# Keep the channel sums of four images in PSUM across all units, flush the other twelve through three banks, and double-buffer the weights

A Trainium2 kernel in raw Bass, reviewed for correctness before it was run.

## The reference

~~~python
import numpy as np
import jax
import jax.numpy as jnp
def _softmax(x, axis=-1):
    return jax.nn.softmax(x, axis=axis)
def _gelu(x):
    return jax.nn.gelu(x, approximate=True)
def _silu(x):
    return jax.nn.silu(x)
def _sigmoid(x):
    return jax.nn.sigmoid(x)
def _layernorm(x, axis=-1, eps=1e-5):
    m = jnp.mean(x, axis=axis, keepdims=True)
    v = jnp.var(x, axis=axis, keepdims=True)
    return (x - m) / jnp.sqrt(v + eps)
def _scatter_add(tgt, idx, src, axis=0):
    return tgt.at[idx].add(src)
def _segment_sum(src, seg, n):
    return jax.ops.segment_sum(src, seg, n)
kernel_name = 'mk_conv_preact_d1_conv_nchw64_3bdc3f'
def setup_inputs(seed: int = 0):
    np.random.seed(seed)
    _w = jnp.asarray
    def _rec_inputs():
        import jax
        import jax.numpy as jnp
        _gk = jax.random.key(seed)
        x = -7.791e-05 + 0.5477 * jax.random.normal(jax.random.fold_in(_gk, 1), (16, 64, 256, 256), jnp.float32)
        return x
    x = _rec_inputs()
    def _L0_conv_setup():
        import jax, jax.numpy as jnp
        import numpy as np
        EPS = 0.001
        key = jax.random.key(seed)
        k1, k2 = jax.random.split(key)
        B, C, W, H = (16, 64, 256, 256)
        x = jax.random.normal(k1, (B, C, W, H), dtype=jnp.float32)
        keep = (jax.random.uniform(k2, (B, W, H)) < 0.3).astype(jnp.float32)
        x = x * keep[:, None, :, :]
        return {'x': x}
    _L0_conv_all = _L0_conv_setup()
    _L0_conv_in = {k: v for k, v in _L0_conv_all.items() if k in ()}
    del _L0_conv_all
    return {
        "x": x,
    }
def reference(x):
    import jax
    import jax.numpy as jnp
    def _L0_conv_ref(x):
        import jax, jax.numpy as jnp
        import numpy as np
        EPS = 0.001
        B, C, W, H = x.shape
        x1 = x.sum(axis=1)
        m = x1 != 0
        mf = m.astype(x.dtype)
        n = mf.sum(axis=(1, 2))
        Nmax = n.max()
        pad = Nmax - n
        total = (B * Nmax).astype(x.dtype)
        x00 = x[:, :, 0, 0]
        sum_c = jnp.einsum('bcwh,bwh->c', x, mf) + jnp.einsum('bc,b->c', x00, pad)
        mean = sum_c / total
        d = x - mean[None, :, None, None]
        var = (jnp.einsum('bcwh,bwh->c', d * d, mf) + jnp.einsum('bc,b->c', (x00 - mean[None, :]) ** 2, pad)) / total
        inv = 1.0 / jnp.sqrt(var + EPS)
        xn = x * inv[None, :, None, None]
        out = jnp.where(m[:, None, :, :], xn, x)
        has_pad = (pad > 0)[:, None]
        out = out.at[:, :, 0, 0].set(jnp.where(has_pad, x00 * inv[None, :], out[:, :, 0, 0]))
        return out
    def _gn(v, G=32, eps=1e-5):
        B_, C_, H_, W_ = v.shape
        g = v.reshape(B_, G, C_ // G, H_, W_)
        m = jnp.mean(g, axis=(2, 3, 4), keepdims=True)
        s = jnp.var(g, axis=(2, 3, 4), keepdims=True)
        return ((g - m) / jnp.sqrt(s + eps)).reshape(v.shape)
    def _ln_c(v, eps=1e-6):
        m = jnp.mean(v, axis=1, keepdims=True)
        s = jnp.var(v, axis=1, keepdims=True)
        return (v - m) / jnp.sqrt(s + eps)
    def _ln_t(v, eps=1e-5):
        m = jnp.mean(v, axis=-1, keepdims=True)
        s = jnp.var(v, axis=-1, keepdims=True)
        return (v - m) / jnp.sqrt(s + eps)
    def _to_tokens(v):
        B_, C_, H_, W_ = v.shape
        return v.reshape(B_, C_, H_ * W_).transpose(0, 2, 1)
    def _from_tokens(t, like):
        B_, C_, H_, W_ = like.shape
        return t.transpose(0, 2, 1).reshape(B_, C_, H_, W_)
    x = x + _L0_conv_ref(_gn(x))
    return x
_drawn_inputs = setup_inputs
def setup_inputs(seed=0):
    import zlib
    import numpy as np
    out = dict(_drawn_inputs(seed))
    spreads = {}
    factors = {}
    for name, (base, spread) in spreads.items():
        noise = np.random.default_rng([zlib.crc32(name.encode()), seed]).standard_normal(out[name].shape)
        drawn = base * np.exp(spread * noise) if base else spread * noise
        out[name] = jnp.asarray(drawn.astype(out[name].dtype))
    for name, factor in factors.items():
        out[name] = (out[name] * factor).astype(out[name].dtype)
    return out
~~~

## The kernel before

This version passed the check below.

~~~python
from contextlib import ExitStack
import concourse.bass as bass
from concourse import mybir
ALU = mybir.AluOpType
ACT = mybir.ActivationFunctionType
F32 = mybir.dt.float32
U8 = mybir.dt.uint8
I32 = mybir.dt.int32
AX_X = mybir.AxisListType.X
P = 128
GROUPS = 32
GN_EPS = 1e-5
BN_EPS = 1e-3
BLK = 512
HALVES = 2
TILE_IMAGES = 4
RING = 10
FLUSH_BANKS = 7
WEIGHT_PARTS = 4
TRIPLE = 3
def norm_conv_kernel(nc: bass.Bass, x: bass.AP, out: bass.AP):
    B, C, W, H = x.shape
    UNITS = GROUPS
    UNIT_C = C // GROUPS
    ROWS = P // UNIT_C
    N = W * H // ROWS
    BLOCKS = N // BLK
    UNIT_TILES = B // TILE_IMAGES
    TILES = UNITS * UNIT_TILES
    TILE_N = TILE_IMAGES * N
    TILE_BLOCKS = TILE_IMAGES * BLOCKS
    UNIT_BLOCKS = B * BLOCKS
    BLOCK_STATS = 2 * TRIPLE
    FOLDS = 2 * BLOCKS
    FOLD_N = BLK // 2
    assert UNIT_C == 2 and BLOCKS == 2 and ROWS * BLOCKS == P and RING * TILE_N == 10 * 4096
    WEIGHED = B // WEIGHT_PARTS
    SMALLS = 4
    HALF_UNIT = 0.5
    LAST = UNITS - 1
    ADDS_BEFORE = {8: (0, 1, 2, 3, 4), 10: (5,), 12: (6,), 14: (7,), 16: (8, 9, 10), 18: (11,), 20: (12,), 22: (13,), 24: (14, 15)}
    APART = TILE_IMAGES
    def sum_order(u):
        return list(range(B)) if u < LAST else list(range(APART, B)) + list(range(APART))
    x_rows, out_rows = (t.rearrange("b c w h -> b (c w h)").rearrange("b (u p n) -> u p b n", u=UNITS, p=P) for t in (x, out))
    ctx = ExitStack()
    with ctx:
        def sb(name, shape, dt=F32):
            return ctx.enter_context(nc.sbuf_tensor(name, shape, dt))
        def psum(name, shape):
            return ctx.enter_context(nc.psum_tensor(name, shape, F32))
        def sem(name):
            return ctx.enter_context(nc.semaphore(name))
        slots = sb("slots", [P, RING * TILE_N])
        weights = sb("weights", [P, B, ROWS])
        sums = sb("sums", [P, B, BLK])
        stats = sb("stats", [P, 2, UNIT_BLOCKS * BLOCK_STATS])
        group_mean = sb("group_mean", [P, UNITS * B])
        group_rstd = sb("group_rstd", [P, UNITS * B])
        group_bias = sb("group_bias", [P, 2, B])
        out_scale = sb("out_scale", [P, 2, B])
        out_bias = sb("out_bias", [P, 2, B])
        dev = sb("dev", [P, B, FOLDS])
        spread = sb("spread", [P, B, FOLDS])
        by_image = sb("by_image", [P, 6, B])
        var, std, half, guess, newton, rstd_square = (by_image[:, i, :] for i in range(6))
        col = sb("col", [P, 11])
        (z_sum, shifted_sum, var_sum, bn_std, bn_half, bn_guess, bn_newton, bn_inv, n_max, inv_total, bn_mean_col) = (
            col[:, i:i + 1] for i in range(11))
        eps = sb("eps", [P, 2])
        group_avg = sb("group_avg", [P, P])
        chan_avg = sb("chan_avg", [P, P])
        pair_sum = sb("pair_sum", [P, ROWS])
        minus_pair_sum = sb("minus_pair_sum", [P, ROWS])
        unit_matrix = slots[:, (RING - 1) * TILE_N:(RING - 1) * TILE_N + P]
        n_part = sb("n_part", [P, B])
        n_row = sb("n_row", [P, 1])[:, :]
        left_out = sb("left_out", [1, 1], I32)
        HALF = B // HALVES * N
        tile_x, tile_a, tile_b, held, tile_y = (slots[:, i * HALF:(i + 1) * HALF] for i in range(5))
        mask = held[:, 0:HALF // 2].bitcast(U8).rearrange("p (a n) -> p a n", a=HALVES)
        APART_TILE, NOT_ZERO_TILE = TILES - RING, TILES - RING + 1
        not_zero = slots[:, NOT_ZERO_TILE % RING * TILE_N:NOT_ZERO_TILE % RING * TILE_N + B * BLK // 4].bitcast(U8).rearrange(
            "p (k n) -> p k n", k=B)
        first_g = held[:, 6144:6144 + UNITS * B]
        first_work = held[:, 6656:6656 + UNITS * B]
        tile_sums = held[:, 7168:7168 + UNITS * HALVES]
        by_unit = held[:, 7232:7232 + 10 * UNITS].rearrange("p (i t) -> p i t", i=10)
        (total, from_pad, bn_mean, bn_var, all_std, all_half, all_guess, all_newton, all_inv, both) = (
            by_unit[:, i, :] for i in range(10))
        few = held[:, 7680:7680 + 3 * B + 1]
        pad, has_pad, n_image, first_row = few[:, 0:B], few[:, B:2 * B], few[:, 2 * B:3 * B], few[:, 3 * B:3 * B + 1]
        flush = [psum(f"flush{i}", [P, BLK]) for i in range(FLUSH_BANKS)]
        small_ps = psum("small_ps", [P, BLK])
        mean_ps, var_ps = (small_ps[:, i * B * FOLDS:(i + 1) * B * FOLDS] for i in range(2))
        bn_mean_ps, bn_var_ps, count_ps = (small_ps[:, 128 + i:129 + i] for i in range(3))
        consts_ready = sem("consts_ready")
        matrices_ready = sem("matrices_ready")
        loaded = [sem(f"loaded{i}") for i in range(RING)]
        stored = [sem(f"stored{i}") for i in range(RING)]
        summed = sem("summed")
        dve_step = sem("dve_step")
        small_in = sem("small_in")
        small_out = sem("small_out")
        sqrt_in = sem("sqrt_in")
        sqrt_out = sem("sqrt_out")
        rstd_ready = sem("rstd_ready")
        scale_ready = sem("scale_ready")
        weights_ready = sem("weights_ready")
        image_summed = sem("image_summed")
        added = sem("added")
        out_ready = sem("out_ready")
        flag_ready = sem("flag_ready")
        last_loaded = [sem(f"last_loaded{i}") for i in range(TILE_IMAGES)]
        last_stored = sem("last_stored")
        mask_given = sem("mask_given")
        mask_spread = sem("mask_spread")
        tile_loaded = sem("tile_loaded")
        tile_step = sem("tile_step")
        tile_used = sem("tile_used")
        tile_out = sem("tile_out")
        tile_stored = sem("tile_stored")
        CONSTS, MATRICES = 8, 2
        HALF_IMAGES = B // HALVES
        SUM_STEPS, SQUARE_STEPS, OUT_STEPS = 3, 4, 5
        MASK_MOVES = UNIT_C * BLOCKS
        GENERAL_TILES = UNITS * HALVES
        def in_ring(j):
            at = j % RING * TILE_N
            return slots[:, at:at + TILE_N].rearrange("p (i n) -> p i n", i=TILE_IMAGES)
        def in_dram(rows, j):
            i = j % UNIT_TILES * TILE_IMAGES
            return rows[j // UNIT_TILES, :, i:i + TILE_IMAGES, :]
        def image_in_ring(u, i):
            return in_ring(u * UNIT_TILES + i // TILE_IMAGES)[:, i % TILE_IMAGES, :]
        def triples(u):
            return stats[:, u % 2, :].rearrange("p (i f t) -> p i f t", i=B, t=TRIPLE)
        def out_in_ring(u, i):
            return in_ring(APART_TILE)[:, i, :] if u == LAST and i < APART else image_in_ring(u, i)
        def wait_for_sum(engine, u, i):
            engine.wait_ge(image_summed, (u * B + sum_order(u).index(i) + 1) * BLOCKS)
        def added_with(u, i):
            return u * B + sum_order(u).index(i) + 1
        def wait_for_all_stores(engine):
            for j in range(TILES - RING, TILES - UNIT_TILES):
                engine.wait_ge(stored[j % RING], 16 * (j // RING + 1))
            engine.wait_ge(last_stored, 16 * B)
        block = ctx.enter_context(nc.Block())
        @block.sync
        def _(sp):
            for j in range(TILES):
                if j == RING - 1:
                    sp.wait_ge(matrices_ready, MATRICES)
                if j >= RING:
                    sp.wait_ge(stored[j % RING], 16 * (j // RING))
                if j < TILES - 1:
                    sp.dma_start(in_ring(j), in_dram(x_rows, j)).then_inc(loaded[j % RING], 16)
                else:
                    for i in range(TILE_IMAGES):
                        sp.dma_start(in_ring(j)[:, i, :], in_dram(x_rows, j)[:, i, :]).then_inc(last_loaded[i], 16)
            for i in range(B):
                sp.wait_ge(out_ready, LAST * B + i + 1)
                sp.dma_start(out_rows[LAST, :, i, :], out_in_ring(LAST, i)).then_inc(last_stored, 16)
            sp.wait_ge(flag_ready, 1)
            any_left_out = sp.value_load(left_out[0:1, 0:1], min_val=0, max_val=B * W * H)
            wait_for_all_stores(sp)
            with sp.If(any_left_out > 0):
                sp.wait_ge(mask_given, 1)
                for c in range(UNIT_C):
                    for k in range(BLOCKS):
                        into = mask[c * ROWS:(c + 1) * ROWS, :, :].rearrange("p a (i k n) -> p (a i) k n", k=BLOCKS, n=BLK)
                        sp.dma_start(into[:, :, k, :], not_zero[k * ROWS:(k + 1) * ROWS, :, :]).then_inc(mask_spread, 16)
                def half_in_dram(rows, u, a):
                    return rows[bass.ds(u, 1), :, a * HALF_IMAGES:(a + 1) * HALF_IMAGES, :].rearrange("o p i n -> (o p) i n")
                def on_chip(v):
                    return v.rearrange("p (i n) -> p i n", i=HALF_IMAGES)
                for sweep in range(2):
                    with sp.Fori(0, UNITS) as u:
                        for a in range(HALVES):
                            sp.wait_ge(tile_used, u * HALVES + (sweep * GENERAL_TILES + a + 1))
                            sp.dma_start(on_chip(tile_x), half_in_dram(x_rows, u, a)).then_inc(tile_loaded, 16)
                sp.sem_inc(tile_stored, 16)
                with sp.Fori(0, UNITS) as u:
                    for a in range(HALVES):
                        sp.wait_ge(tile_used, u * HALVES + (2 * GENERAL_TILES + a + 1))
                        sp.dma_start(on_chip(tile_x), half_in_dram(x_rows, u, a)).then_inc(tile_loaded, 16)
                        sp.wait_ge(tile_out, u * HALVES + (a + 1))
                        sp.dma_start(half_in_dram(out_rows, u, a), on_chip(tile_y)).then_inc(tile_stored, 16)
                sp.wait_ge(tile_stored, (GENERAL_TILES + 1) * 16)
            sp.nop()
        @block.gpsimd
        def _(pool):
            pool.memset(unit_matrix, HALF_UNIT).then_inc(consts_ready, 1)
            pool.memset(group_avg[:, :], 1.0 / (P * FOLDS)).then_inc(consts_ready, 1)
            pool.memset(chan_avg[:, :], 0.0).then_inc(consts_ready, 1)
            pool.memset(eps[:, 0:1], GN_EPS).then_inc(consts_ready, 1)
            pool.memset(eps[:, 1:2], BN_EPS).then_inc(consts_ready, 1)
            pool.wait_ge(consts_ready, 5)
            pool.affine_select(out=unit_matrix, in_=unit_matrix, compare_op=ALU.is_equal, fill=0.0, base=0,
                               pattern=[[-1, P]], channel_multiplier=1).then_inc(consts_ready, 1)
            for c in range(UNIT_C):
                rows = slice(c * ROWS, (c + 1) * ROWS)
                pool.wait_ge(consts_ready, 6 + c)
                pool.memset(chan_avg[rows, rows], 1.0 / (ROWS * B * FOLDS)).then_inc(consts_ready, 1)
            pool.wait_ge(consts_ready, CONSTS)
            pool.wait_ge(matrices_ready, MATRICES)
            for u in range(UNITS):
                pool.wait_ge(rstd_ready, u + 1)
                matrix = pair_sum if u < LAST else minus_pair_sum
                for first in sorted(range(0, B, WEIGHED), key=sum_order(u).index):
                    if u:
                        wait_for_sum(pool, u - 1, max(range(first, first + WEIGHED), key=sum_order(u - 1).index))
                    at = u * B + first
                    pool.tensor_tensor(weights[:, first:first + WEIGHED, :],
                                       matrix[:, :].unsqueeze(1).to_broadcast([P, WEIGHED, ROWS]),
                                       group_rstd[:, at:at + WEIGHED].unsqueeze(2).to_broadcast([P, WEIGHED, ROWS]),
                                       ALU.mult).then_inc(weights_ready, 1)
            pool.nop()
        @block.scalar
        def _(act):
            act.wait_ge(consts_ready, CONSTS)
            nc.scalar.activation(bn_std, eps[:, 0:1], ACT.Sqrt).then_inc(sqrt_out, 1)
            def put_out(u, i):
                nc.scalar.activation(out_in_ring(u, i), image_in_ring(u, i), ACT.Identity, bias=out_bias[:, u % 2, i:i + 1],
                                     scale=out_scale[:, u % 2, i:i + 1]).then_inc(out_ready, 1)
            def store(u, t):
                j = u * UNIT_TILES + t
                act.wait_ge(out_ready, (j + 1) * TILE_IMAGES)
                act.dma_start(in_dram(out_rows, j), in_ring(j)).then_inc(stored[j % RING], 16)
            for u in range(UNITS):
                act.wait_ge(sqrt_in, u + 1)
                nc.scalar.activation(std, var, ACT.Sqrt, bias=eps[:, 0:1]).then_inc(sqrt_out, 1)
                act.wait_ge(small_out, u * SMALLS + 4)
                nc.scalar.activation(bn_std, bn_var_ps, ACT.Sqrt, bias=eps[:, 1:2]).then_inc(sqrt_out, 1)
                act.wait_ge(scale_ready, (u + 1) * 2)
                for i in range(B):
                    if u == LAST and i == 0:
                        act.wait_ge(stored[APART_TILE % RING], 16 * (APART_TILE // RING + 1))
                    if u < LAST or i >= APART:
                        wait_for_sum(act, u, i)
                    put_out(u, i)
                    if u < LAST and i and i % TILE_IMAGES == 0:
                        store(u, i // TILE_IMAGES - 1)
                if u < LAST:
                    store(u, UNIT_TILES - 1)
            act.wait_ge(flag_ready, 1)
            any_left_out = act.value_load(left_out[0:1, 0:1], min_val=0, max_val=B * W * H)
            with act.If(any_left_out > 0):
                act.wait_ge(sqrt_in, UNITS + 1)
                nc.scalar.activation(all_std, bn_var, ACT.Sqrt).then_inc(sqrt_out, 1)
            act.nop()
        @block.tensor
        def _(pe):
            def small(n, out_, lhsT, rhs, start=True, stop=True):
                pe.wait_ge(small_in, n)
                nc.tensor.matmul(out_, lhsT, rhs, start=start, stop=stop).then_inc(small_out, 1)
            pe.wait_ge(consts_ready, CONSTS)
            pe.wait_ge(matrices_ready, MATRICES)
            def statistics(u):
                small(u * SMALLS + 1, mean_ps, group_avg[:, :], triples(u)[:, :, :, 1])
                small(u * SMALLS + 2, var_ps, group_avg[:, :], spread[:, :, :])
                small(u * SMALLS + 3, bn_mean_ps, chan_avg[:, :], z_sum)
                pe.wait_ge(small_in, u * SMALLS + 4)
                nc.tensor.matmul(bn_var_ps, chan_avg[:, :], var_sum, start=True, stop=False)
                nc.tensor.matmul(bn_var_ps, chan_avg[:, :], shifted_sum, start=False, stop=True).then_inc(small_out, 1)
            def channel_sums(u):
                for at, i in enumerate(sum_order(u)):
                    m = u * B + at
                    bank = flush[m % FLUSH_BANKS]
                    pe.wait_ge(weights_ready, u * WEIGHT_PARTS + at // WEIGHED + 1)
                    if m >= FLUSH_BANKS:
                        pe.wait_ge(added, m + 1 - FLUSH_BANKS)
                    for k in range(BLOCKS):
                        nc.tensor.matmul(bank[k * ROWS:(k + 1) * ROWS, :], weights[:, i, :],
                                         image_in_ring(u, i)[:, k * BLK:(k + 1) * BLK],
                                         start=True, stop=True).then_inc(image_summed, 1)
            for u in range(UNITS):
                statistics(u)
                channel_sums(u)
            small(UNITS * SMALLS + 1, count_ps, group_avg[:, :], n_row)
            pe.wait_ge(flag_ready, 1)
            any_left_out = pe.value_load(left_out[0:1, 0:1], min_val=0, max_val=B * W * H)
            with pe.If(any_left_out > 0):
                small(UNITS * SMALLS + 2, small_ps[:, 0:B], group_avg[:, :], n_part[:, :])
                small(UNITS * SMALLS + 3, small_ps[:, 64:64 + UNITS], chan_avg[:, :], total)
                small(UNITS * SMALLS + 4, small_ps[:, 128:128 + UNITS], chan_avg[:, :], total)
            pe.nop()
        @block.vector
        def _(dve):
            V = nc.vector
            steps = [0]
            def note(ins):
                steps[0] += 1
                ins.then_inc(dve_step, 1)
                return steps[0]
            def link(ins):
                note(ins)
                dve.wait_ge(dve_step, steps[0])
            def product_with_sum(out_, a, b, total_, scale=1.0):
                return V.scalar_tensor_tensor(out=out_, in0=a, scalar=scale, in1=b, op0=ALU.mult, op1=ALU.mult, accum_out=total_)
            def over_folds(v):
                return v.unsqueeze(2).to_broadcast([P, B, FOLDS])
            dve.wait_ge(consts_ready, CONSTS)
            V.tensor_tensor(pair_sum[:, :], unit_matrix[:, 0:ROWS], unit_matrix[:, ROWS:P], ALU.add).then_inc(matrices_ready, 1)
            dve.wait_ge(matrices_ready, 1)
            V.tensor_scalar(minus_pair_sum[:, :], pair_sum[:, :], -1.0, None, ALU.mult).then_inc(matrices_ready, 1)
            def block_stats(u, k):
                j = u * UNIT_TILES + k // TILE_BLOCKS
                if j == TILES - 1 and k % BLOCKS == 0:
                    dve.wait_ge(last_loaded[k % TILE_BLOCKS // BLOCKS], 16)
                elif k % TILE_BLOCKS == 0:
                    dve.wait_ge(loaded[j % RING], 16 * (j // RING + 1))
                source = in_ring(j).rearrange("p i n -> p (i n)")[:, k % TILE_BLOCKS * BLK:(k % TILE_BLOCKS + 1) * BLK]
                last = V.bn_stats(stats[:, u % 2, k * BLOCK_STATS:(k + 1) * BLOCK_STATS], source)
                if k == UNIT_BLOCKS - 1:
                    last.then_inc(summed, 1)
            def add_sums(u, i):
                bank, share = flush[(added_with(u, i) - 1) % FLUSH_BANKS][:, :], group_bias[:, u % 2, i:i + 1]
                wait_for_sum(dve, u, i)
                if u == 0:
                    V.tensor_scalar(sums[:, i, :], bank, share, None, ALU.add).then_inc(added, 1)
                else:
                    dve.wait_ge(added, added_with(u - 1, i))
                    V.scalar_tensor_tensor(out=sums[:, i, :], in0=bank, scalar=share, in1=sums[:, i, :],
                                           op0=ALU.add, op1=ALU.add).then_inc(added, 1)
            def statistics(u, meanwhile):
                at = slice(u * B, (u + 1) * B)
                mean, rstd, bias = group_mean[:, at], group_rstd[:, at], group_bias[:, u % 2, :]
                means, squares = triples(u)[:, :, :, 1], triples(u)[:, :, :, 2]
                dve.wait_ge(summed, u + 1)
                dve.sem_inc(small_in, 1)
                meanwhile(1)
                dve.wait_ge(small_out, u * SMALLS + 1)
                link(V.tensor_reduce(mean, mean_ps.rearrange("p (i f) -> p i f", f=FOLDS), AX_X, ALU.add))
                link(V.tensor_tensor(dev[:, :, :], means, over_folds(mean), ALU.subtract))
                link(V.tensor_tensor(spread[:, :, :], dev[:, :, :], dev[:, :, :], ALU.mult))
                V.scalar_tensor_tensor(out=spread[:, :, :], in0=squares, scalar=1.0 / FOLD_N, in1=spread[:, :, :],
                                       op0=ALU.mult, op1=ALU.add).then_inc(small_in, 1)
                meanwhile(1)
                dve.wait_ge(small_out, u * SMALLS + 2)
                V.tensor_reduce(var, var_ps.rearrange("p (i f) -> p i f", f=FOLDS), AX_X, ALU.add).then_inc(sqrt_in, 1)
                dve.wait_ge(sqrt_in, u + 1)
                had_half = note(V.tensor_scalar(half, var, GN_EPS, -0.5, ALU.add, ALU.mult))
                meanwhile(1)
                dve.wait_ge(sqrt_out, 2 * u + 2)
                link(V.reciprocal(guess, std))
                link(V.tensor_tensor(newton, guess, guess, ALU.mult))
                dve.wait_ge(dve_step, had_half)
                link(V.tensor_tensor(newton, newton, half, ALU.mult))
                link(V.scalar_tensor_tensor(out=rstd, in0=newton, scalar=1.5, in1=guess, op0=ALU.add, op1=ALU.mult))
                product_with_sum(dev[:, :, :], dev[:, :, :], over_folds(rstd), z_sum).then_inc(small_in, 1)
                V.scalar_tensor_tensor(out=bias, in0=mean, scalar=-1.0, in1=rstd, op0=ALU.mult,
                                       op1=ALU.mult).then_inc(rstd_ready, 1)
                link(V.tensor_tensor(rstd_square, rstd, rstd, ALU.mult))
                link(product_with_sum(spread[:, :, :], squares, over_folds(rstd_square), var_sum, 1.0 / FOLD_N))
                meanwhile(1)
                dve.wait_ge(small_in, u * SMALLS + 3)
                dve.wait_ge(small_out, u * SMALLS + 3)
                link(V.tensor_scalar(dev[:, :, :], dev[:, :, :], bn_mean_ps, None, ALU.subtract))
                product_with_sum(spread[:, :, :], dev[:, :, :], dev[:, :, :], shifted_sum).then_inc(small_in, 1)
                meanwhile(2)
                dve.wait_ge(sqrt_out, 2 * u + 3)
                note(V.reciprocal(bn_guess, bn_std))
                link(V.tensor_scalar(bn_half, bn_var_ps, BN_EPS, -0.5, ALU.add, ALU.mult))
                link(V.tensor_scalar(bn_newton, bn_half, bn_guess, bn_guess, ALU.mult, ALU.mult))
                dve.wait_ge(rstd_ready, u + 1)
                link(V.tensor_scalar(bn_inv, bn_newton, 1.5, bn_guess, ALU.add, ALU.mult))
                V.tensor_scalar(out_scale[:, u % 2, :], rstd, bn_inv, 1.0, ALU.mult, ALU.add).then_inc(scale_ready, 1)
                V.tensor_scalar(out_bias[:, u % 2, :], bias, bn_inv, None, ALU.mult).then_inc(scale_ready, 1)
            AHEAD = 6
            for u in range(UNITS):
                for k in range(AHEAD if u else 0, UNIT_BLOCKS):
                    if u:
                        for i in ADDS_BEFORE.get(k, ()):
                            add_sums(u - 1, i)
                    block_stats(u, k)
                ahead = [0]
                def meanwhile(n):
                    if u + 1 < UNITS:
                        for k in range(ahead[0], ahead[0] + n):
                            block_stats(u + 1, k)
                    ahead[0] += n
                statistics(u, meanwhile)
                assert ahead[0] == AHEAD
            def count(i):
                wait_for_sum(dve, LAST, i)
                bank = flush[(added_with(LAST, i) - 1) % FLUSH_BANKS][:, :]
                dve.wait_ge(added, added_with(LAST - 1, i))
                V.scalar_tensor_tensor(out=not_zero[:, i, :], in0=bank, scalar=group_bias[:, LAST % 2, i:i + 1],
                                       in1=sums[:, i, :], op0=ALU.subtract, op1=ALU.not_equal,
                                       accum_out=n_part[:, i:i + 1]).then_inc(added, 1)
            dve.wait_ge(stored[NOT_ZERO_TILE % RING], 16 * (NOT_ZERO_TILE // RING + 1))
            for i in sum_order(LAST):
                count(i)
            dve.wait_ge(added, UNITS * B)
            V.tensor_reduce(n_row, n_part[:, :], AX_X, ALU.add).then_inc(small_in, 1)
            dve.wait_ge(small_out, UNITS * SMALLS + 1)
            V.tensor_scalar(left_out[0:1, 0:1], count_ps[0:1, :], -float(P * FOLDS), float(B * W * H),
                            ALU.mult, ALU.add).then_inc(flag_ready, 1)
            def general():
                wait_for_all_stores(dve)
                dve.sem_inc(mask_given, 1)
                link(V.memset(first_row, 0.0))
                for c in range(UNIT_C):
                    link(V.memset(first_row[c * ROWS:c * ROWS + 1, :], 1.0))
                dve.sem_inc(small_in, 1)
                dve.wait_ge(small_out, UNITS * SMALLS + 2)
                link(V.tensor_scalar(n_image, small_ps[:, 0:B], float(P * FOLDS), None, ALU.mult))
                link(V.tensor_reduce(n_max, n_image, AX_X, ALU.max))
                link(V.tensor_scalar(pad, n_image, -1.0, n_max, ALU.mult, ALU.add))
                link(V.tensor_scalar(has_pad, pad, 0.0, first_row, ALU.is_gt, ALU.mult))
                link(V.tensor_scalar(pad, pad, first_row, None, ALU.mult))
                link(V.tensor_scalar(inv_total, n_max, float(B), 1.0, ALU.mult, ALU.max))
                link(V.reciprocal(inv_total, inv_total))
                dve.wait_ge(mask_spread, 16 * MASK_MOVES)
                def then(k, ins):
                    ins.then_inc(tile_step, 1)
                    dve.wait_ge(tile_step, k)
                def column(table, u, a):
                    return table[:, bass.ds(u * HALVES + a, 1)]
                def tile_g(sweep, u, a, k):
                    dve.wait_ge(tile_loaded, u * (HALVES * 16) + (sweep * GENERAL_TILES + a + 1) * 16)
                    for i in range(HALF_IMAGES):
                        at = bass.ds(u * B + (a * HALF_IMAGES + i), 1)
                        last = V.tensor_scalar(tile_a[:, i * N:(i + 1) * N], tile_x[:, i * N:(i + 1) * N], group_mean[:, at],
                                               group_rstd[:, at], ALU.subtract, ALU.mult)
                    then(k, last)
                def images_of(v):
                    return v.rearrange("p (u i) -> p u i", i=B)
                def over_units(v):
                    return v.unsqueeze(1).to_broadcast([P, UNITS, B])
                def over_batch(first):
                    link(V.tensor_tensor(images_of(first_work), images_of(first), over_units(pad), ALU.mult))
                    link(V.tensor_reduce(from_pad, images_of(first_work), AX_X, ALU.add))
                    halves = tile_sums.rearrange("p (u a) -> p u a", a=HALVES)
                    link(V.tensor_tensor(both, halves[:, :, 0], halves[:, :, 1], ALU.add))
                    link(V.tensor_tensor(total, both, from_pad, ALU.add))
                    dve.sem_inc(small_in, 1)
                dve.sem_inc(tile_used, 1)
                with dve.Fori(0, UNITS) as u:
                    for a in range(HALVES):
                        k = u * (HALVES * SUM_STEPS) + a * SUM_STEPS
                        tile_g(0, u, a, k + 1)
                        then(k + 2, V.tensor_copy(first_g[:, bass.ds(u * B + a * HALF_IMAGES, HALF_IMAGES)],
                                                  tile_a.rearrange("p (i n) -> p i n", n=N)[:, :, 0]))
                        then(k + 3, V.scalar_tensor_tensor(out=tile_b, in0=tile_a, scalar=1.0, in1=mask[:, a, :], op0=ALU.mult,
                                                           op1=ALU.mult, accum_out=column(tile_sums, u, a)))
                        dve.sem_inc(tile_used, 1)
                over_batch(first_g)
                dve.wait_ge(small_out, UNITS * SMALLS + 3)
                link(V.tensor_scalar(bn_mean, small_ps[:, 64:64 + UNITS], float(ROWS * B * FOLDS), inv_total, ALU.mult, ALU.mult))
                BEFORE = GENERAL_TILES * SUM_STEPS
                with dve.Fori(0, UNITS) as u:
                    for a in range(HALVES):
                        k = u * (HALVES * SQUARE_STEPS) + (a * SQUARE_STEPS + BEFORE)
                        tile_g(1, u, a, k + 1)
                        then(k + 2, V.tensor_scalar(tile_b, tile_a, bn_mean[:, bass.ds(u, 1)], None, ALU.subtract))
                        then(k + 3, V.tensor_tensor(tile_a, tile_b, mask[:, a, :], ALU.mult))
                        then(k + 4, V.scalar_tensor_tensor(out=tile_b, in0=tile_a, scalar=1.0, in1=tile_a, op0=ALU.mult,
                                                           op1=ALU.mult, accum_out=column(tile_sums, u, a)))
                        dve.sem_inc(tile_used, 1)
                link(V.tensor_tensor(images_of(first_g), images_of(first_g), bn_mean.unsqueeze(2).to_broadcast([P, UNITS, B]),
                                     ALU.subtract))
                link(V.tensor_tensor(first_g, first_g, first_g, ALU.mult))
                over_batch(first_g)
                dve.wait_ge(small_out, UNITS * SMALLS + 4)
                link(V.tensor_scalar(bn_var, small_ps[:, 128:128 + UNITS], float(ROWS * B * FOLDS), inv_total, ALU.mult, ALU.mult))
                link(V.tensor_scalar(bn_var, bn_var, BN_EPS, None, ALU.add))
                dve.sem_inc(sqrt_in, 1)
                dve.wait_ge(sqrt_out, 2 * UNITS + 2)
                link(V.reciprocal(all_guess, all_std))
                link(V.tensor_tensor(all_newton, all_guess, all_guess, ALU.mult))
                link(V.tensor_tensor(all_newton, all_newton, bn_var, ALU.mult))
                link(V.tensor_scalar(all_newton, all_newton, -0.5, 1.5, ALU.mult, ALU.add))
                link(V.tensor_tensor(all_inv, all_newton, all_guess, ALU.mult))
                firsts = mask.rearrange("p a (i n) -> p (a i) n", n=N)[:, :, 0]
                link(V.tensor_tensor(firsts, firsts, has_pad, ALU.max))
                BEFORE += GENERAL_TILES * SQUARE_STEPS
                with dve.Fori(0, UNITS) as u:
                    for a in range(HALVES):
                        k = u * (HALVES * OUT_STEPS) + (a * OUT_STEPS + BEFORE)
                        tile_g(2, u, a, k + 1)
                        then(k + 2, V.tensor_scalar(tile_b, mask[:, a, :], -1.0, 1.0, ALU.mult, ALU.add))
                        dve.wait_ge(tile_stored, u * (HALVES * 16) + (a + 1) * 16)
                        then(k + 3, V.scalar_tensor_tensor(out=tile_y, in0=mask[:, a, :], scalar=all_inv[:, bass.ds(u, 1)],
                                                           in1=tile_b, op0=ALU.mult, op1=ALU.add))
                        then(k + 4, V.tensor_tensor(tile_b, tile_a, tile_y, ALU.mult))
                        then(k + 5, V.tensor_tensor(tile_y, tile_b, tile_x, ALU.add))
                        dve.sem_inc(tile_used, 1)
                        dve.sem_inc(tile_out, 1)
            dve.wait_ge(flag_ready, 1)
            any_left_out = dve.value_load(left_out[0:1, 0:1], min_val=0, max_val=B * W * H)
            with dve.If(any_left_out > 0):
                general()
            dve.nop()
def kernel(x):
    import numpy as _np
    import concourse.bacc as _bacc
    from concourse.bass_utils import run_bass_kernel_spmd as _run
    nc = _bacc.Bacc("TRN2", target_bir_lowering=False, num_devices=1)
    a = _np.ascontiguousarray(x)
    x_dram = nc.dram_tensor("in_x_dram", a.shape, mybir.dt.from_np(a.dtype), kind="ExternalInput").ap()
    out_dram = nc.dram_tensor("out_0_dram", a.shape, F32, kind="ExternalOutput").ap()
    norm_conv_kernel(nc, x_dram, out_dram)
    r = _run(nc, [{"in_x_dram": a}], core_ids=[0])
    return r.results[0]["out_0_dram"]
~~~

## The change

The change cuts VectorE work. For every fourth image the channel sum now stays in its own PSUM bank and TensorE accumulates it over all 32 units, so VectorE no longer adds that image's sum each unit. The mean share of these images, formerly added by VectorE, becomes a second matmul of the same weights against a broadcast `minus_mean` column. The other twelve images still go through flush banks, now three, and the weights get two buffers.

~~~diff
--- before.py
+++ after.py
@@ -14,10 +14,10 @@
 BLK = 512
 HALVES = 2
 TILE_IMAGES = 4
 RING = 10
-FLUSH_BANKS = 7
-WEIGHT_PARTS = 4
+FLUSH_BANKS = 3
+KEPT_BANKS = 4
 TRIPLE = 3
 def norm_conv_kernel(nc: bass.Bass, x: bass.AP, out: bass.AP):
     B, C, W, H = x.shape
     UNITS = GROUPS
@@ -33,16 +33,22 @@
     BLOCK_STATS = 2 * TRIPLE
     FOLDS = 2 * BLOCKS
     FOLD_N = BLK // 2
     assert UNIT_C == 2 and BLOCKS == 2 and ROWS * BLOCKS == P and RING * TILE_N == 10 * 4096
-    WEIGHED = B // WEIGHT_PARTS
+    EVERY = B // KEPT_BANKS
+    kept = [i for i in range(B) if i % EVERY == EVERY - 1]
+    flushed = [i for i in range(B) if i not in kept]
+    ADDS = len(flushed)
     SMALLS = 4
+    WEIGHT_PARTS = B // EVERY
     HALF_UNIT = 0.5
     LAST = UNITS - 1
-    ADDS_BEFORE = {8: (0, 1, 2, 3, 4), 10: (5,), 12: (6,), 14: (7,), 16: (8, 9, 10), 18: (11,), 20: (12,), 22: (13,), 24: (14, 15)}
+    ADDS_BEFORE = {8: (0, 1, 2), 10: (3,), 12: (4,), 14: (5,), 16: (6, 7), 18: (8,), 20: (9,), 22: (10,), 24: (11,)}
     APART = TILE_IMAGES
     def sum_order(u):
         return list(range(B)) if u < LAST else list(range(APART, B)) + list(range(APART))
+    def flush_order(u):
+        return [i for i in sum_order(u) if i in flushed]
     x_rows, out_rows = (t.rearrange("b c w h -> b (c w h)").rearrange("b (u p n) -> u p b n", u=UNITS, p=P) for t in (x, out))
     ctx = ExitStack()
     with ctx:
         def sb(name, shape, dt=F32):
@@ -51,10 +57,10 @@
             return ctx.enter_context(nc.psum_tensor(name, shape, F32))
         def sem(name):
             return ctx.enter_context(nc.semaphore(name))
         slots = sb("slots", [P, RING * TILE_N])
-        weights = sb("weights", [P, B, ROWS])
-        sums = sb("sums", [P, B, BLK])
+        weights = sb("weights", [P, 2, B, ROWS])
+        sums = sb("sums", [P, ADDS, BLK])
         stats = sb("stats", [P, 2, UNIT_BLOCKS * BLOCK_STATS])
         group_mean = sb("group_mean", [P, UNITS * B])
         group_rstd = sb("group_rstd", [P, UNITS * B])
         group_bias = sb("group_bias", [P, 2, B])
@@ -70,8 +76,9 @@
         eps = sb("eps", [P, 2])
         group_avg = sb("group_avg", [P, P])
         chan_avg = sb("chan_avg", [P, P])
         pair_sum = sb("pair_sum", [P, ROWS])
+        minus_mean = sb("minus_mean", [P, 2, B])
         minus_pair_sum = sb("minus_pair_sum", [P, ROWS])
         unit_matrix = slots[:, (RING - 1) * TILE_N:(RING - 1) * TILE_N + P]
         n_part = sb("n_part", [P, B])
         n_row = sb("n_row", [P, 1])[:, :]
@@ -90,8 +97,9 @@
             by_unit[:, i, :] for i in range(10))
         few = held[:, 7680:7680 + 3 * B + 1]
         pad, has_pad, n_image, first_row = few[:, 0:B], few[:, B:2 * B], few[:, 2 * B:3 * B], few[:, 3 * B:3 * B + 1]
         flush = [psum(f"flush{i}", [P, BLK]) for i in range(FLUSH_BANKS)]
+        stay = [psum(f"stay{i}", [P, BLK]) for i in range(KEPT_BANKS)]
         small_ps = psum("small_ps", [P, BLK])
         mean_ps, var_ps = (small_ps[:, i * B * FOLDS:(i + 1) * B * FOLDS] for i in range(2))
         bn_mean_ps, bn_var_ps, count_ps = (small_ps[:, 128 + i:129 + i] for i in range(3))
         consts_ready = sem("consts_ready")
@@ -109,8 +117,9 @@
         weights_ready = sem("weights_ready")
         image_summed = sem("image_summed")
         added = sem("added")
         out_ready = sem("out_ready")
+        counted = sem("counted")
         flag_ready = sem("flag_ready")
         last_loaded = [sem(f"last_loaded{i}") for i in range(TILE_IMAGES)]
         last_stored = sem("last_stored")
         mask_given = sem("mask_given")
@@ -139,9 +148,9 @@
             return in_ring(APART_TILE)[:, i, :] if u == LAST and i < APART else image_in_ring(u, i)
         def wait_for_sum(engine, u, i):
             engine.wait_ge(image_summed, (u * B + sum_order(u).index(i) + 1) * BLOCKS)
         def added_with(u, i):
-            return u * B + sum_order(u).index(i) + 1
+            return u * ADDS + flush_order(u).index(i) + 1
         def wait_for_all_stores(engine):
             for j in range(TILES - RING, TILES - UNIT_TILES):
                 engine.wait_ge(stored[j % RING], 16 * (j // RING + 1))
             engine.wait_ge(last_stored, 16 * B)
@@ -203,19 +212,23 @@
                 pool.wait_ge(consts_ready, 6 + c)
                 pool.memset(chan_avg[rows, rows], 1.0 / (ROWS * B * FOLDS)).then_inc(consts_ready, 1)
             pool.wait_ge(consts_ready, CONSTS)
             pool.wait_ge(matrices_ready, MATRICES)
+            def weigh(u, first, n, matrix):
+                at = u * B + first
+                return pool.tensor_tensor(weights[:, u % 2, first:first + n, :], matrix.unsqueeze(1).to_broadcast([P, n, ROWS]),
+                                          group_rstd[:, at:at + n].unsqueeze(2).to_broadcast([P, n, ROWS]), ALU.mult)
             for u in range(UNITS):
                 pool.wait_ge(rstd_ready, u + 1)
-                matrix = pair_sum if u < LAST else minus_pair_sum
-                for first in sorted(range(0, B, WEIGHED), key=sum_order(u).index):
-                    if u:
-                        wait_for_sum(pool, u - 1, max(range(first, first + WEIGHED), key=sum_order(u - 1).index))
-                    at = u * B + first
-                    pool.tensor_tensor(weights[:, first:first + WEIGHED, :],
-                                       matrix[:, :].unsqueeze(1).to_broadcast([P, WEIGHED, ROWS]),
-                                       group_rstd[:, at:at + WEIGHED].unsqueeze(2).to_broadcast([P, WEIGHED, ROWS]),
-                                       ALU.mult).then_inc(weights_ready, 1)
+                if u >= 2:
+                    wait_for_sum(pool, u - 2, B - 1)
+                parts = [list(range(w * EVERY, (w + 1) * EVERY)) for w in range(WEIGHT_PARTS)]
+                for part in sorted(parts, key=lambda part: sum_order(u).index(part[0])):
+                    if u < LAST:
+                        weigh(u, part[0], EVERY, pair_sum[:, :]).then_inc(weights_ready, 1)
+                    else:
+                        weigh(u, part[0], EVERY - 1, minus_pair_sum[:, :]).then_inc(weights_ready, 1)
+                        weigh(u, part[-1], 1, pair_sum[:, :]).then_inc(weights_ready, 1)
             pool.nop()
         @block.scalar
         def _(act):
             act.wait_ge(consts_ready, CONSTS)
@@ -264,17 +277,26 @@
                 nc.tensor.matmul(bn_var_ps, chan_avg[:, :], var_sum, start=True, stop=False)
                 nc.tensor.matmul(bn_var_ps, chan_avg[:, :], shifted_sum, start=False, stop=True).then_inc(small_out, 1)
             def channel_sums(u):
                 for at, i in enumerate(sum_order(u)):
-                    m = u * B + at
-                    bank = flush[m % FLUSH_BANKS]
-                    pe.wait_ge(weights_ready, u * WEIGHT_PARTS + at // WEIGHED + 1)
-                    if m >= FLUSH_BANKS:
-                        pe.wait_ge(added, m + 1 - FLUSH_BANKS)
+                    if u < LAST:
+                        pe.wait_ge(weights_ready, u * WEIGHT_PARTS + at // EVERY + 1)
+                    else:
+                        pe.wait_ge(weights_ready, u * WEIGHT_PARTS + at // EVERY * 2 + (2 if i in kept else 1))
+                    if i in kept:
+                        bank, first, final = stay[kept.index(i)], u == 0, u == LAST
+                    else:
+                        m = u * ADDS + flush_order(u).index(i)
+                        bank, first, final = flush[m % FLUSH_BANKS], True, True
+                        if m >= FLUSH_BANKS:
+                            pe.wait_ge(added, m + 1 - FLUSH_BANKS)
                     for k in range(BLOCKS):
-                        nc.tensor.matmul(bank[k * ROWS:(k + 1) * ROWS, :], weights[:, i, :],
+                        nc.tensor.matmul(bank[k * ROWS:(k + 1) * ROWS, :], weights[:, u % 2, i, :],
                                          image_in_ring(u, i)[:, k * BLK:(k + 1) * BLK],
-                                         start=True, stop=True).then_inc(image_summed, 1)
+                                         start=first, stop=final and i not in kept).then_inc(image_summed, 1)
+                        if i in kept:
+                            nc.tensor.matmul(bank[k * ROWS:(k + 1) * ROWS, :], weights[:, u % 2, i, :],
+                                             minus_mean[:, u % 2, i:i + 1].to_broadcast([P, BLK]), start=False, stop=final)
             for u in range(UNITS):
                 statistics(u)
                 channel_sums(u)
             small(UNITS * SMALLS + 1, count_ps, group_avg[:, :], n_row)
@@ -314,15 +336,16 @@
                 last = V.bn_stats(stats[:, u % 2, k * BLOCK_STATS:(k + 1) * BLOCK_STATS], source)
                 if k == UNIT_BLOCKS - 1:
                     last.then_inc(summed, 1)
             def add_sums(u, i):
+                at = flushed.index(i)
                 bank, share = flush[(added_with(u, i) - 1) % FLUSH_BANKS][:, :], group_bias[:, u % 2, i:i + 1]
                 wait_for_sum(dve, u, i)
                 if u == 0:
-                    V.tensor_scalar(sums[:, i, :], bank, share, None, ALU.add).then_inc(added, 1)
+                    V.tensor_scalar(sums[:, at, :], bank, share, None, ALU.add).then_inc(added, 1)
                 else:
                     dve.wait_ge(added, added_with(u - 1, i))
-                    V.scalar_tensor_tensor(out=sums[:, i, :], in0=bank, scalar=share, in1=sums[:, i, :],
+                    V.scalar_tensor_tensor(out=sums[:, at, :], in0=bank, scalar=share, in1=sums[:, at, :],
                                            op0=ALU.add, op1=ALU.add).then_inc(added, 1)
             def statistics(u, meanwhile):
                 at = slice(u * B, (u + 1) * B)
                 mean, rstd, bias = group_mean[:, at], group_rstd[:, at], group_bias[:, u % 2, :]
@@ -331,8 +354,9 @@
                 dve.sem_inc(small_in, 1)
                 meanwhile(1)
                 dve.wait_ge(small_out, u * SMALLS + 1)
                 link(V.tensor_reduce(mean, mean_ps.rearrange("p (i f) -> p i f", f=FOLDS), AX_X, ALU.add))
+                note(V.tensor_scalar(minus_mean[:, u % 2, :], mean, -1.0, None, ALU.mult))
                 link(V.tensor_tensor(dev[:, :, :], means, over_folds(mean), ALU.subtract))
                 link(V.tensor_tensor(spread[:, :, :], dev[:, :, :], dev[:, :, :], ALU.mult))
                 V.scalar_tensor_tensor(out=spread[:, :, :], in0=squares, scalar=1.0 / FOLD_N, in1=spread[:, :, :],
                                        op0=ALU.mult, op1=ALU.add).then_inc(small_in, 1)
@@ -370,10 +394,10 @@
             AHEAD = 6
             for u in range(UNITS):
                 for k in range(AHEAD if u else 0, UNIT_BLOCKS):
                     if u:
-                        for i in ADDS_BEFORE.get(k, ()):
-                            add_sums(u - 1, i)
+                        for m in ADDS_BEFORE.get(k, ()):
+                            add_sums(u - 1, flushed[m])
                     block_stats(u, k)
                 ahead = [0]
                 def meanwhile(n):
                     if u + 1 < UNITS:
@@ -383,17 +407,22 @@
                 statistics(u, meanwhile)
                 assert ahead[0] == AHEAD
             def count(i):
                 wait_for_sum(dve, LAST, i)
-                bank = flush[(added_with(LAST, i) - 1) % FLUSH_BANKS][:, :]
-                dve.wait_ge(added, added_with(LAST - 1, i))
-                V.scalar_tensor_tensor(out=not_zero[:, i, :], in0=bank, scalar=group_bias[:, LAST % 2, i:i + 1],
-                                       in1=sums[:, i, :], op0=ALU.subtract, op1=ALU.not_equal,
-                                       accum_out=n_part[:, i:i + 1]).then_inc(added, 1)
+                if i in kept:
+                    V.tensor_scalar(not_zero[:, i, :], stay[kept.index(i)][:, :], 0.0, 0.0, ALU.not_equal, ALU.add,
+                                    accum_out=n_part[:, i:i + 1]).then_inc(counted, 1)
+                else:
+                    bank = flush[(added_with(LAST, i) - 1) % FLUSH_BANKS][:, :]
+                    dve.wait_ge(added, added_with(LAST - 1, i))
+                    V.scalar_tensor_tensor(out=not_zero[:, i, :], in0=bank, scalar=group_bias[:, LAST % 2, i:i + 1],
+                                           in1=sums[:, flushed.index(i), :], op0=ALU.subtract, op1=ALU.not_equal,
+                                           accum_out=n_part[:, i:i + 1]).then_inc(added, 1)
             dve.wait_ge(stored[NOT_ZERO_TILE % RING], 16 * (NOT_ZERO_TILE // RING + 1))
             for i in sum_order(LAST):
                 count(i)
-            dve.wait_ge(added, UNITS * B)
+            dve.wait_ge(counted, len(kept))
+            dve.wait_ge(added, UNITS * ADDS)
             V.tensor_reduce(n_row, n_part[:, :], AX_X, ALU.add).then_inc(small_in, 1)
             dve.wait_ge(small_out, UNITS * SMALLS + 1)
             V.tensor_scalar(left_out[0:1, 0:1], count_ps[0:1, :], -float(P * FOLDS), float(B * W * H),
                             ALU.mult, ALU.add).then_inc(flag_ready, 1)
~~~

## The check

The check is the build for the chip, then a run in the instruction-level simulator with its race detector on. The run must end, and the outputs must be finite and agree with the reference within bounds. The ways it can end:

A. it passes
B. a data race: two accesses to the same memory (SBUF, PSUM or DRAM) that nothing orders, a PSUM bank conflict among them
C. a semaphore race: a wait that different increments can meet, or an increment or clear that is not ordered with a wait and can change what the wait sees
D. deadlock or hang: instructions wait on each other for ever, whether the build finds the cycle, the simulator stops, or the run times out
E. NaN or inf turns up in an output or on the way
F. wrong values: finite, but they differ from the reference by more than the check allows
G. a read of memory that was never written or still holds another tile's data, or an access out of bounds
H. the build refuses the kernel: no space, an operand or instruction that the hardware rules do not allow, or a check of the builder such as low-precision accumulation
I. the chip stops the program with an error

## The review, before the run

**Sizes.** `kept` is [3, 7, 11, 15] and `ADDS` is 12. PSUM holds 3 flush banks, 4 stay banks and `small_ps`, exactly eight. In SBUF, `weights` grows by 4 KiB per partition, `sums` shrinks by 8 KiB and `minus_mean` adds 128 bytes. All of this fits.

**Stay banks, PE against VectorE (least trusted).** For a kept image PE issues four matmuls: data k=0, correction k=0, data k=1, correction k=1. Only the data matmuls carry `.then_inc(image_summed, 1)`. The correction `minus_mean[:, u % 2, i:i + 1].to_broadcast([P, BLK]), start=False, stop=final` increments nothing.

The reader is `count(i)`, which does `wait_for_sum(dve, LAST, i)` and then reads all 128 partitions of `stay[kept.index(i)][:, :]`. For image 7, `sum_order(31)` gives index 3, so the wait is for (496 + 4) * 2 = 1000. The 1000th increment comes from the k=1 data matmul. The k=1 correction, which writes partitions 64–127 of the same bank, is issued after it and is not covered.

The k=0 correction is covered, because it precedes the k=1 data matmul on PE. Nothing else in `count` helps: the kept branch waits on no further semaphore, and earlier counts wait only for smaller values. The same hole exists for images 11, 15 and 3.

The overlap is also real in time. VectorE is normally waiting on that increment while PE goes straight into a 512-column fp32 matmul. The Trainium skill's PSUM page treats a PE write and a VectorE read of one bank and quadrant at once as a collision. Even without a report, the comparison with 0.0 could see a sum that lacks its last mean share. That would rarely change a mask bit, so wrong values are not the likely first symptom.

**Weights.** GpSimd waits `wait_for_sum(pool, u - 2, B - 1)`, which likewise misses the last correction of image 15. Here another chain closes it. `rstd_ready` u+1 needs `small_out` from PE's `statistics(u)`, and PE issues that after `channel_sums(u-1)`. Matmuls complete in order, so all reads of unit u-2 are done.

**`weights_ready`.** There are four increments per unit up to unit 30, then eight in unit 31. The PE targets `at // EVERY + 1`, and `at // EVERY * 2 + (2 if i in kept else 1)`, match GpSimd's part order, which in unit 31 is [4..7], [8..11], [12..15], [0..3].

**`minus_mean`.** It is written after `link` on `mean`. PE reads it behind `weights_ready`, which follows `rstd_ready` from a later VectorE instruction. Reuse after two units is behind `small_out` of `statistics(u)`. Safe.

**Flush banks and deadlock.** PE uses `flush[m % 3]` and waits `added >= m - 2`. VectorE reads `flush[(added_with - 1) % 3]`, the same bank. Add n needs PE flush n, which needs add n-3. `ADDS_BEFORE` covers 0 to 11 once, before `statistics(u)`, so PE can finish `channel_sums(u-1)`. The stored and loaded chain reaches back to units whose adds are complete. `added` ends at 384 = `UNITS * ADDS`, and `counted` at 4. No cycle found.

**Accumulation flags.** `start=first` is set only in unit 0, once per half. The halves lie in different quadrants, so one start does not clear the other's bits. The corrections use `start=False`. Later units add to written bits.

**Numerics.** `pair_sum` entries are 0.5, so weights times `minus_mean` over two partitions give -mean * rstd, equal to `group_bias`. In unit 31, kept images use `pair_sum` and flushed ones `minus_pair_sum`, which matches the two forms of `count`. `tensor_scalar` with `not_equal`, `add` and fp32 `accum_out` counts correctly.

**Other buffers.** ACT overwrites an image after its data matmul, and the correction does not read the image. `not_zero` sits in tile 119's slot behind its store. No unwritten read found.

Chances: A 6%, B 85%, C 1%, D 2%, E 1%, F 2%, G 1%, H 2%, I 0%.

Forecast: B

## The result

The version failed with a data race.

~~~text
PsumBankConflict: PSUM bank conflict (core 0): DVE READ(stay1) and the earlier PE WRITE(stay1) both use PSUM bank 4, partitions 64-95, and nothing orders them: the earlier instruction is PE instruction #1410 and engine DVE is only synchronized with PE instructions through #1409. Two engines may not access one 2048-byte PSUM bank within the same 32-partition quadrant at the same time, reads included and whether or not their bytes overlap (here partitions 64-127 on PE and 0-127 on DVE): the bank is one single-ported RAM per partition and the hardware does not arbitrate. On trn2 the NEFF runs to completion and NRT reports TRAINIUM_NC_ERROR_TYPE_PSUM_COLLISION (NRT_EXEC_COMPLETED_WITH_ERR, code 1004), a colliding read can return corrupted data and a colliding Activation or DVE write is mostly dropped; measured for every pairing of a PE write, an Activation read or write and a DVE read or write in one block, clean across quadrants and across banks. Order the two with a semaphore wait, or put them on different banks. (neuron-cc's scheduler fences such pairs, in a pass concourse does not run; Tile serializes the accesses to each PSUM bank.)
Prior Instruction I-4519 :  PE Matmult out=[dt.float32@stay1_set+32768:[[512, 64], [1, 512]]] in=[dt.float32@minus_mean_set+23:[[32, 128], [0, 512]], dt.float32@weights_set+1472:[[2048, 128], [1, 64]]] start_tensor_calc=False stop_tensor_calc=True tile_size=(128, 64) tile_position=(0, 64) 
Current Instruction I-8374 : DVE TensorScalarPtr wait:S[image_summed]>=1000 out=[dt.uint8@slots_set+151040:[[163840, 128], [1, 512]], dt.float32@n_part_set+7:[[16, 128], [1, 1]]] in=[dt.float32@stay1_set:[[512, 128], [1, 512]], 0, 0] op0=AluOpType.not_equal reverse0=False op1=AluOpType.add reverse1=False apply_transpose=False is_tensor_scalar_addr=False is_scalar_tensor_tensor=False is_tensor_tensor_scan=False negate_second_output=False  update:S[counted]++1
~~~

## The repair

A later version passed the same check. Against the failing version:

~~~diff
--- before.py
+++ after.py
@@ -283,19 +283,21 @@
                     else:
                         pe.wait_ge(weights_ready, u * WEIGHT_PARTS + at // EVERY * 2 + (2 if i in kept else 1))
                     if i in kept:
-                        bank, first, final = stay[kept.index(i)], u == 0, u == LAST
+                        bank = stay[kept.index(i)]
                     else:
                         m = u * ADDS + flush_order(u).index(i)
-                        bank, first, final = flush[m % FLUSH_BANKS], True, True
+                        bank = flush[m % FLUSH_BANKS]
                         if m >= FLUSH_BANKS:
                             pe.wait_ge(added, m + 1 - FLUSH_BANKS)
                     for k in range(BLOCKS):
-                        nc.tensor.matmul(bank[k * ROWS:(k + 1) * ROWS, :], weights[:, u % 2, i, :],
-                                         image_in_ring(u, i)[:, k * BLK:(k + 1) * BLK],
-                                         start=first, stop=final and i not in kept).then_inc(image_summed, 1)
+                        into, weight = bank[k * ROWS:(k + 1) * ROWS, :], weights[:, u % 2, i, :]
+                        source = image_in_ring(u, i)[:, k * BLK:(k + 1) * BLK]
                         if i in kept:
-                            nc.tensor.matmul(bank[k * ROWS:(k + 1) * ROWS, :], weights[:, u % 2, i, :],
-                                             minus_mean[:, u % 2, i:i + 1].to_broadcast([P, BLK]), start=False, stop=final)
+                            nc.tensor.matmul(into, weight, source, start=u == 0, stop=False)
+                            nc.tensor.matmul(into, weight, minus_mean[:, u % 2, i:i + 1].to_broadcast([P, BLK]),
+                                             start=False, stop=u == LAST).then_inc(image_summed, 1)
+                        else:
+                            nc.tensor.matmul(into, weight, source, start=True, stop=True).then_inc(image_summed, 1)
             for u in range(UNITS):
                 statistics(u)
                 channel_sums(u)
~~~

## Which parts matter

Each of these was run through the same check:

- only the part of the repair at lines 293 to 298 (from `nc.tensor.matmul(bank[k * ROWS:(k + 1) * ROWS, :], weights[:, u % 2, i`) of the failing version: passed the check

## Why

**The fault.** For a kept image the failing version issues two matmuls per half. Only the first signals:

- the data matmul ends with `start=first, stop=final and i not in kept).then_inc(image_summed, 1)`;
- the correction, `minus_mean[:, u % 2, i:i + 1].to_broadcast([P, BLK]), start=False, stop=final)`, writes the same rows of the same bank afterwards and increments nothing.

`image_summed` used to mean that an image's bank was finished. For kept images it now means that everything except the last correction is finished. The reader was not told. `count(i)` calls `wait_for_sum(dve, LAST, i)` and then reads all of `stay[kept.index(i)][:, :]`.

**The arithmetic.** In unit 31 `sum_order` starts at image 4, so image 7 has index 3 and is the first kept image counted. Its wait is (31 * 16 + 3 + 1) * 2 = 1000, the `wait:S[image_summed]>=1000` in the message.

The PE numbers can be counted too:

- `statistics` issues 5 matmuls per unit.
- Twelve flushed images take 2 each and four kept images take 4 each, so a unit is 45.
- Units 0 to 30 give 1395, the statistics of unit 31 bring 1400, and images 4, 5 and 6 bring 1406.
- Image 7 is then data k=0 at 1407, correction k=0 at 1408, data k=1 at 1409 and correction k=1 at 1410.

The 1000th increment sits on #1409. The checker says DVE is synchronized through #1409 and that the unordered write is #1410.

The operands agree. `minus_mean_set+23` is 16 + 7, `weights_set+1472` is 1024 + 7 * 64, and partitions 64–127 are the k=1 half. With three flush banks and `stay0` ahead of it, `stay1` is bank 4.

The k=0 correction is safe because it precedes #1409 on PE. Units 0 to 30 show no conflict because VectorE does not read the stay banks before `count`. By the code, images 11, 15 and 3 have the same hole. The run stopped at image 7, so that is not run.

**The repair.** In the repair the kept branch issues the data matmul without an increment and puts `.then_inc(image_summed, 1)` on the correction:

`start=False, stop=u == LAST).then_inc(image_summed, 1)`

There are still two increments per image, so no wait value changes. The 1000th increment now comes from the last write to that bank for image 7. No later matmul writes `stay1`, so the read is ordered after every write. This is a cure, since it adds the missing order.

ScalarE's `wait_for_sum` also becomes slightly later for kept images, which is harmless to ordering.

The part at lines 293 to 298 alone passed the check. The two edits that drop `first, final` from the `bank` assignments are therefore tidying. The start and stop flags keep their values for kept and flushed images alike: for kept ones `u == 0` and `False` on the data matmul, `False` and `u == LAST` on the correction. The names `into`, `weight` and `source` only shorten the calls.

**Not settled.** The runs do not show whether the failing version would also have given wrong outputs. The conflict was reported first. A value lacking its mean share would often still be non-zero, so the mask might have survived.

## On a chip

Yes, if the two accesses overlap in time: the Trainium skill's PSUM page says a PE write and a VectorE read of one bank and quadrant raise a collision error (status 1004), and that colliding reads return wrong data. Such a read here feeds `n_part`, from which the kernel decides whether the general path runs, and `not_zero`, the mask which that path uses; whether the final output would change is not shown.

## The review in hindsight

The review was right. The deciding step was to list the four matmuls of a kept image in issue order and ask which one carries the increment that the reader waits for: "The 1000th increment comes from the k=1 data matmul. The k=1 correction, which writes partitions 64–127 of the same bank, is issued after it and is not covered." The tool named that image's bank (`stay1`), the wait value, the correction matmul and its partition range.

It also separated the covered k=0 correction from the uncovered k=1 one. For `weights`, where the same late correction escapes GpSimd's wait, it found the other chain through `rstd_ready` and `small_out`. The failing run reached unit 31 with no report on `weights`. The repair's pass does not test that chain, because the moved increment also brings the late correction under GpSimd's wait.

One remark was not needed and was not checked: that VectorE "is normally waiting on that increment". The report rests on the missing order, whatever the timing.

## What to carry to other kernels

When a second instruction is added behind one that signals completion, and it writes the same buffer, check that the increment sits on the last writer; otherwise a wait that the earlier increment meets covers one write too few. Count the increments up to the reader's wait value and name the instruction that supplies the last one; this wait does not order anything issued after it, so look for another chain that does. In PSUM judge this by bank and 32-partition quadrant: the earlier half here was safe and the later one was not.
